# A change to a kernel

A Trainium2 kernel in raw Bass. Each change is traced through the code before it is run; then its result is given, and at the end why.

## The inputs

From the reference program:

~~~python
kernel_name = 'mk_seq_preln_d1_jaxref_r8_0c5eb3'
~~~

The reference program's inputs, by name, type and shape:

~~~text
L0_attn_x: float32 [32, 256, 128]
L0_attn_Wq: float32 [128, 128]
L0_attn_Wk: float32 [128, 128]
L0_attn_Wv: float32 [128, 128]
L0_attn_Wo: float32 [128, 128]
L0_ffn_gate_kernel: float32 [128, 16]
L0_ffn_gate_bias: float32 [16]
L0_ffn_w_gate: float32 [16, 128, 64]
L0_ffn_w_up: float32 [16, 128, 64]
L0_ffn_w_down: float32 [16, 64, 128]
L0_ffn_sw_gate: float32 [128, 128]
L0_ffn_sw_up: float32 [128, 128]
L0_ffn_sw_down: float32 [128, 128]
~~~

## The kernel

This version passes the check below. Parts that the changes do not touch are left out, as marked.

~~~python
from collections import namedtuple
from contextlib import ExitStack
import concourse.bass as bass
from concourse import mybir
F32 = mybir.dt.float32
F32R = mybir.dt.float32r
BF16 = mybir.dt.bfloat16
ALU = mybir.AluOpType
ACT = mybir.ActivationFunctionType
AX_X = mybir.AxisListType.X
P = 128
B, T, C = 32, 256, 128
H, D, W = 16, 8, 64
E, M = 16, 64
TOP_K, N_GROUP, TOPK_GROUP, ROUTE_SCALE = 4, 4, 2, 2.5
EPS = 1e-5
Q_SCALE = float(D) ** -0.5
GB = 2
NG = B // GB
TOK = GB * T
NT = TOK // P
Q = 32
NQ = T // Q
NSB = GB * NQ
HG = H // 4
KW = W + Q
NU = NSB // 2
NP = E // 2
NF = NP + 1
assert NU == NP == 8
STEPS = 8
LN1 = 3
XT = 4
QP, KP, VP, VB = 5, 6, 6, 7
SC = 8
TR = 9
PV = (12, 13, 16, 17)
OE = 13
OT, ON, OW = 14, 15, 16
LN2 = 17
XT2 = 19
LG = 24
RT = 24
CT = 27
SH = 25
FF = 28
SP_BUFS = 4
DN = 29
YE = 37
RING = (3, 6)
EARLY, POST, LATE, WEIGHTS = range(4)
USES = sorted([(stage % STEPS, place, stage) for place, stages in (
    (EARLY, (VP, LG)), (LATE, (XT, QP, KP, XT2, XT2 + 4, SH)),
    (POST, (OT, OT + 4, ON, ON + 4, OW, OW + 4, SH)), (WEIGHTS, (CT,)))
    for stage in stages])
assert len({use[:2] for use in USES}) == len(USES)
SPLIT = ((LATE, XT), (LATE, XT2), (LATE, XT2 + 4))
LOOP_FIRST, LOOP_END = 4, NG
LAST_SLOT = NG - 1 + YE // STEPS
Slot = namedtuple("Slot", "n par fixed pair")
Use = namedtuple("Use", "bank before high")
Group = namedtuple("Group", "n par fixed")
def at(slot, s, stage, stride=1, count=1):
    for k in range(count):
        d = stage + k * stride
        if d % STEPS == s:
            off = d // STEPS
            if slot.fixed and not 0 <= slot.n - off < NG:
                return None, 0
            return Group(slot.n - off, (slot.par + off) % 2, slot.fixed), k
    return None, 0
def shared_use(slot, s, place):
    def before(n, s, place):
        return [(b, stage) for m in range(n + 1) for a, b, stage in USES
                if 0 <= m - stage // STEPS < NG and (m < n or (a, b) < (s, place))]
    def counts(stages, bank):
        mine = stages[bank::2]
        return len(mine), sum(stage in SPLIT for stage in mine)
    stages = before(slot.n if slot.fixed else LOOP_FIRST + slot.par, s, place)
    bank = len(stages) % 2
    count, high = counts(stages, bank)
    if not slot.fixed:
        first, after = (counts(before(n, 0, 0), bank) for n in (LOOP_FIRST, LOOP_FIRST + 2))
        turns = slot.pair - LOOP_FIRST // 2
        count, high = turns * (after[0] - first[0]) + count, turns * (after[1] - first[1]) + high
    return Use(bank, count, high)
def filling(slot):
    return slot.fixed and slot.n < 3
def draining(slot):
    return slot.fixed and slot.n >= NG
def slot_before(slot):
    if slot.fixed:
        return Slot(slot.n - 1, 1 - slot.par, True, None)
    return Slot(slot.n - 1, 1 - slot.par, False, slot.pair - (slot.par == 0))
def turn(g):
    return (g.n - g.par) * 8 + 16
def spread_turn(g, k):
    return 32 * (g.n * (NP // SP_BUFS) + k // SP_BUFS + 1)
CONSTS = {"ident": P, "headrow": 4, "grouprow": HG, "headcol": 32, "lower": N_GROUP * N_GROUP,
          "band": 2 * KW, "ident4": P, "spreadq": 4 * P}
CONST_AT, CONST_COLS = {}, 0
for _name, _cols in CONSTS.items():
    CONST_AT[_name] = CONST_COLS
    CONST_COLS += _cols
KEPT = CONST_AT["band"]
WQ, WK, WV, WO, GK = 0, C, 2 * C, 3 * C, 4 * C
WG = GK + E
WU = WG + NF * P
W_COLS = WU + NF * P
LOADS, FFN_LOADS = 4, 6
PREPARE = 4
ORDER_PER_SLOT = 5
ROUTING_DVE, ROUTING_POOL = 8, 5
NO_SCORE, GROUP_IN = -3.0e38, 2.0 ** 60
def preln_block_kernel(nc, x, w_att, gate_b, w_gu, w_down, sw_down, consts, out):
    with ExitStack() as ctx:
        def sb(name, shape, dt=F32):
            return ctx.enter_context(nc.sbuf_tensor(name, shape, dt))
        def sem(name):
            return ctx.enter_context(nc.semaphore(name))
# ... lines 121 to 129 left out
        X = sb("X", [P, 2, NT, C])
# ... lines 131 to 158 left out
        OUT = sb("OUT", [P, 2, NT, C])
        xn2 = sb("xn2", [P, 2, C])
        x2_hi = sb("x2_hi", [P, 2, TOK], F32R)
# ... lines 162 to 175 left out
        comb = sb("comb", [P, NT, E])
        cT = sb("cT", [E, TOK])
        th = sb("th", [P, TOK])
        th_s = sb("th_s", [P, TOK])
        fa = sb("fa", [P, TOK])
        gate = sb("gate", [P, 2, TOK])
        tu = sb("tu", [P, 2, TOK])
        spread = sb("spread", [P, SP_BUFS, TOK])
        hh = sb("hh", [P, 2, TOK])
        hs = sb("hs", [P, TOK])
        gate2 = sb("gate2", [P, TOK])
# ... lines 187 to 190 left out
        weights_t = nc.dram_tensor("weights_by_expert", (2, E, TOK), F32, kind="Internal").ap()
        PS = ctx.enter_context(nc.psum_tensor("PS", [P, 8, 512], F32))
        def const(name, rows=P):
            at_ = CONST_AT[name]
            if at_ >= KEPT:
                return cst_stage[0:rows, at_ - KEPT:at_ - KEPT + CONSTS[name]]
            return cst[0:rows, at_:at_ + CONSTS[name]]
        ident = const("ident")
# ... lines 199 to 201 left out
        def by_lane(n):
            return stage[:, n:n + C].rearrange("p (g v d) -> p v g d", g=HG, v=4)
        def as_lanes(ap):
            return ap.rearrange("p (v g d) -> p v g d", v=4, g=HG)
        def tiles(ap):
            return ap.rearrange("p (n c) -> p n c", c=C)
        def blocks(ap):
            return ap.rearrange("p (a q) -> p a q", q=Q)
        def blocks2(ap):
            return ap.rearrange("p (c q) -> p c q", q=Q)
        def blocks3(ap):
            return ap.rearrange("p g (c q) -> p g c q", q=Q)
# ... lines 214 to 230 left out
        s_filled = [sem("shared0_filled"), sem("shared1_filled")]
        s_high = [sem("shared0_high_out"), sem("shared1_high_out")]
# ... lines 233 to 237 left out
        s_p = sem("probs_ready")
# ... lines 239 to 243 left out
        s_cb = sem("combine_ready")
        s_g = sem("gate_in_psum")
        s_u = sem("up_in_psum")
        s_th = sem("tanh_ready")
        s_spread = [sem(f"spread{n}_loaded") for n in range(SP_BUFS)]
        s_wt = sem("weights_by_expert_in_dram")
        s_gate = sem("gate_copied")
        s_ths = sem("shared_tanh_ready")
        s_tu = sem("up_taken")
        s_g2 = sem("weight_times_gate_ready")
        s_h = sem("hidden_ready")
        s_dn = sem("ffn_in_psum")
        s_y = sem("ffn_ready")
        def taken(eng, slot, s, place):
            use = shared_use(slot, s, place)
            eng.wait_ge(s_taken[use.bank], use.before + 1)
        def filled(eng, slot, s, place):
            use = shared_use(slot, s, place)
            eng.wait_ge(s_filled[use.bank], use.before + 1)
            return use.bank, PS[:, RING[use.bank], :]
        x_t = x.rearrange("(g n p) c -> g p n c", n=NT, p=P)
        out_t = out.rearrange("(g n p) c -> g p n c", n=NT, p=P)
        def run_slots(eng, body):
            for n in range(LOOP_FIRST):
                body(Slot(n, n % 2, True, None))
            with eng.Fori(LOOP_FIRST // 2, LOOP_END // 2) as pair_of_slots:
                body(Slot(pair_of_slots * 2, 0, False, pair_of_slots))
                body(Slot(pair_of_slots * 2 + 1, 1, False, pair_of_slots))
            for n in range(LOOP_END, LAST_SLOT + 1):
                body(Slot(n, n % 2, True, None))
        block = ctx.enter_context(nc.Block())
        @block.sync
        def _(sp):
# ... lines 277 to 281 left out
            sp.dma_start(wo[:, :], w_att[:, WO:WO + C]).then_inc(s_wf, 16)
            sp.dma_start(ffn_stage[:, 0:E], w_att[:, GK:WG]).then_inc(s_wf, 16)
            sp.dma_start(ffn_stage[:, E:W_COLS - GK], w_gu).then_inc(s_wf, 16)
            sp.dma_start(wd[:, 0:NP, :], w_down.rearrange("(j p) c -> p j c", p=P)).then_inc(s_wf, 16)
            sp.dma_start(wd[:, NP, :], sw_down).then_inc(s_wf, 16)
            sp.dma_start(bias_b[:, :], gate_b.partition_broadcast(P)).then_inc(s_wf, 16)
            def load_x(sl, g):
                if not (g.fixed and g.n < 2):
                    taken(sp, slot_before(sl), XT % STEPS, LATE)
                sp.dma_start(X[:, g.par, :, :], x_t[g.n]).then_inc(s_x[g.par], 16)
            def spread_out(g, k):
                for e in range(2):
                    sp.dma_start(spread[M * e:M * e + M, k % SP_BUFS, :],
                                 weights_t[g.par, 2 * k + e].partition_broadcast(M)
                                 ).then_inc(s_spread[k % SP_BUFS], 16)
            def slot(sl):
                if not (sl.fixed and not 0 < sl.n < NG):
                    load_x(sl, Group(sl.n, sl.par, sl.fixed))
                for s in range(STEPS):
# ... lines 301 to 312 left out
                    if g:
# ... lines 314 to 317 left out
                        sp.wait_ge(s_wt, 16 * g.n + 16)
                        for k in range(SP_BUFS):
                            spread_out(g, k)
                    g, n = at(sl, s, FF + 1, 1, NP - SP_BUFS)
                    if g:
                        sp.wait_ge(s_h, g.n * NP + n + 1)
                        spread_out(g, n + SP_BUFS)
                    g, _ = at(sl, s, YE)
                    if g:
                        sp.wait_ge(s_y, g.n + 1)
                        sp.dma_start(out_t[g.n], OUT[:, g.par, :, :]).then_inc(s_st[g.par], 16)
            run_slots(sp, slot)
            for par in range(2):
                sp.wait_ge(s_st[par], 16 * NG // 2)
        @block.gpsimd
        def _(pool):
# ... lines 334 to 340 left out
            def slot(sl):
                for s in range(STEPS):
                    if sl.fixed and sl.n == 1 and s == PREPARE:
                        pool.wait_ge(s_wf, 16 * FFN_LOADS)
                        nc.gpsimd.tensor_scalar(bias2[:, :], bias_b[:, :], 2.0, 1.0, ALU.mult,
                                                ALU.add).then_inc(s_pool, 1)
                        nc.gpsimd.tensor_scalar(w_hi[:, GK:W_COLS], ffn_stage[:, :], 1.0, 0.0, ALU.mult,
                                                ALU.add).then_inc(s_cst, 1)
                        pool.wait_ge(s_pool, 8)
                        pool.wait_ge(s_cst, 3)
                        tt(w_lo[:, GK:W_COLS], ffn_stage[:, :], w_hi[:, GK:W_COLS].bitcast(F32),
                           ALU.subtract).then_inc(s_cst, 1)
                    if sl.fixed and sl.n == 0 and s == LN1 + 1:
                        pool.wait_ge(s_w, 16 * LOADS)
                        nc.gpsimd.tensor_scalar(queryrow[:, :], headrow, Q_SCALE, 0.0, ALU.mult,
                                                ALU.add).then_inc(s_pool, 1)
                        tt(keyrow[:, :], grouprow[:, 0:2], grouprow[:, 2:4], ALU.add).then_inc(s_pool, 1)
                        for par in range(2):
                            ones = headcol.unsqueeze(1).broadcast_to([P, NSB * HG, 32])
                            tt(v_bd[:, par, :, :, 1, :].rearrange("p n g f -> p (n g) f"), ones, ones,
                               ALU.mult).then_inc(s_ones, 1)
                    g, k = at(sl, s, FF, 1, NP)
                    if g:
                        if not (g.fixed and g.n == 0 and k == 0):
                            pool.wait_ge(s_h, g.n * NP + k)
                        pool.wait_ge(s_gate, g.n * NP + k + 1)
                        pool.wait_ge(s_spread[k % SP_BUFS], spread_turn(g, k))
                        tt(gate2[:, :], gate[:, k % 2, :], spread[:, k % SP_BUFS, :], ALU.mult).then_inc(s_g2, 1)
                    g, k = at(sl, s, FF, 1, NP)
                    if g and not draining(sl):
                        pool.wait_ge(s_g2, g.n * NP + k + 1)
                        pool.wait_ge(s_tu, g.n * NP + k + 1)
                        tt(hh[:, k % 2, :], gate2[:, :], tu[:, k % 2, :], ALU.mult).then_inc(s_h, 1)
                    g, part = at(sl, s, RT + 2)
                    if g:
                        pool.wait_ge(s_rt, g.n * ROUTING_DVE + 8)
                        tt(kept[:, :, :], ms[:, :, 0:E], m_out[:, :, 0:E], ALU.subtract).then_inc(s_rp, 1)
                        pool.wait_ge(s_rp, g.n * ROUTING_POOL + 5)
                        tt(comb[:, :, :], kept[:, :, :], w_sum[:, :].unsqueeze(2).broadcast_to([P, NT, E]),
                           ALU.mult).then_inc(s_cb, 1)
                    g, part = at(sl, s, RT, 1, 2)
                    if g:
# ... lines 383 to 385 left out
                    if g and part == 0:
                        taken(pool, sl, s, EARLY)
                        tt(sc3, th_r[:, :].rearrange("p (n e) -> p n e", n=NT),
                           bias2[:, :].unsqueeze(1).broadcast_to(full), ALU.add).then_inc(s_rp, 1)
                        pool.wait_ge(s_rp, n0 + 1)
                        tt(pair[:, :, 0:3], s4[:, :, 0:3], s4[:, :, 1:4], ALU.add)
                        tt(pair[:, :, 3:5], s4[:, :, 0:2], s4[:, :, 2:4], ALU.add)
                        tt(pair[:, :, 5:6], s4[:, :, 0:1], s4[:, :, 3:4], ALU.add).then_inc(s_rp, 1)
                    if g and part == 1:
                        pool.wait_ge(s_rt, g.n * ROUTING_DVE + 4)
                        tt(g_in[:, :, :], gs[:, :, 0:N_GROUP], g_out[:, :, 0:N_GROUP], ALU.subtract).then_inc(s_rp, 1)
                        pool.wait_ge(s_rp, n0 + 3)
                        tt(ms[:, :, 0:E].rearrange("p n (g e) -> p n g e", e=4),
                           sc3.rearrange("p n (g e) -> p n g e", e=4),
                           g_in[:, :, :].unsqueeze(3).broadcast_to([P, NT, N_GROUP, 4]), ALU.mult).then_inc(s_rp, 1)
                    g, b = at(sl, s, LN2, 4, GB)
                    if g:
                        turns = g.n * GB + b
                        pool.wait_ge(s_mv2, turns + 1)
                        wide = [P, 2, C]
                        tt(ve2[:, :], mv2[:, :, 1], eps[:, 0:2], ALU.add).then_inc(s_rs2, 1)
                        if b == 1:
                            taken(pool, sl, XT2 % STEPS, LATE)
                        elif not (g.fixed and g.n == 0):
                            taken(pool, slot_before(sl), (XT2 + 4) % STEPS, LATE)
                        tt(xn2[:, :, :], H2[:, g.par, 2 * b:2 * b + 2, :], mv2[:, :, 0:1].broadcast_to(wide),
                           ALU.subtract).then_inc(s_xc2, 1)
# ... lines 413 to 416 left out
                        tt(xn2[:, :, :], xn2[:, :, :], rs2[:, :].unsqueeze(2).broadcast_to(wide),
                           ALU.mult).then_inc(s_xn2, 1)
                    g, _ = at(sl, s, LN1)
                    if g:
                        pool.wait_ge(s_mv1, g.n + 1)
                        wide = [P, NT, C]
                        tt(ve1[:, :], mv1[:, :, 1], eps[:, :], ALU.add).then_inc(s_rs1, 1)
                        tt(X[:, g.par, :, :], X[:, g.par, :, :], mv1[:, :, 0:1].broadcast_to(wide),
                           ALU.subtract).then_inc(s_xc, 1)
# ... lines 426 to 429 left out
                        tt(X[:, g.par, :, :], X[:, g.par, :, :], rs1[:, :].unsqueeze(2).broadcast_to(wide),
                           ALU.mult).then_inc(s_xn1, 1)
            run_slots(pool, slot)
        @block.scalar
        def _(act):
            def copy(dst, src, **kw):
                return nc.scalar.activation(dst, src, ACT.Copy, **kw)
            act.wait_ge(s_w, 16 * LOADS)
            copy(w_hi[:, WQ:WV], stage[:, WQ:WV])
            copy(as_lanes(w_hi[:, WV:WV + C]), by_lane(WV)).then_inc(s_cst, 1)
            def slot(sl):
                for s in range(STEPS):
                    g, _ = at(sl, s, LG)
                    if g:
                        side, bank = filled(act, sl, s, EARLY)
                        nc.scalar.activation(th_r[:, :], bank[:, 0:NT * E], ACT.Tanh,
                                             scale=0.5).then_inc(s_taken[side], 1)
                    g, k = at(sl, s, FF, 1, NP)
                    if g:
                        act.wait_ge(s_g, g.n * NP + k + 1)
                        nc.scalar.activation(th[:, :], PS[:, 4, :], ACT.Tanh, scale=0.5).then_inc(s_th, 1)
                        copy(gate[:, k % 2, :], PS[:, 4, :]).then_inc(s_gate, 1)
                    g, b = at(sl, s, ON, 4, GB)
                    if g:
                        side, bank = filled(act, sl, s, POST)
                        copy(oT[:, :], bank[:, 0:T]).then_inc(s_taken[side], 1)
                    g, b = at(sl, s, XT2, 4, GB)
                    if g:
                        side, bank = filled(act, sl, s, LATE)
                        copy(x2_hi[:, g.par, T * b:T * b + T], bank[:, 0:T]).then_inc(s_high[side], 1)
                    def between_halves():
                        g, _ = at(sl, s, CT)
                        if g:
                            side, bank = filled(act, sl, s, WEIGHTS)
                            if not (g.fixed and g.n == 0):
                                act.wait_ge(s_wt, 16 * g.n)
                            copy(cT[:, :], bank[0:E, :], scale=0.5 * ROUTE_SCALE).then_inc(s_taken[side], 1)
                        g, _ = at(sl, s, SH)
                        if g:
                            side, bank = filled(act, sl, s, POST)
                            nc.scalar.activation(th_s[:, :], bank, ACT.Tanh, scale=0.5).then_inc(s_ths, 1)
                    g, u = at(sl, s, SC, 1, NU)
                    if g and (u >= 2 or not (g.fixed and g.n == 0)):
                        act.wait_ge(s_pt, g.n * NU + u - 1)
                    for rows in range(2):
                        if g:
                            j0 = Q if u % 4 == 0 else 0
                            act.wait_ge(s_m, 2 * (g.n * NU + u) + rows + 1)
                            for n in range(4):
                                tt, e = divmod(n, 2)
                                ins = nc.scalar.activation(
                                    probs[:, u % 2, tt, 2 * rows + e, j0:KW], PS[:, rows, n * KW + j0:n * KW + KW],
                                    ACT.Exp, bias=neg_max[:, rows, n:n + 1])
                            ins.then_inc(s_p, 1)
                        if rows == 0:
                            between_halves()
                    g, b = at(sl, s, OE, 4, GB)
                    if g:
                        act.wait_ge(s_o_ps, g.n * GB + b + 1)
                        copy(o_f[:, :, :], PS[:, 2, :].rearrange("p (j q) -> p j q", j=2)).then_inc(s_o, 1)
                    g, _ = at(sl, s, XT)
                    if g:
                        side, bank = filled(act, sl, s, LATE)
                        copy(xT_hi[:, :], bank).then_inc(s_high[side], 1)
                    g, _ = at(sl, s, QP)
                    if g:
                        if g.fixed and g.n == 0:
                            act.wait_ge(s_pool, 7)
                        side, bank = filled(act, sl, s, LATE)
                        for v in range(4):
                            ins = copy(q_by_head[:, g.par, :, v, :], blocks(bank), scale=queryrow[:, v:v + 1])
                        ins.then_inc(s_taken[side], 1)
                    g, _ = at(sl, s, KP)
                    if g:
                        side, bank = filled(act, sl, s, LATE)
                        for e in range(2):
                            ins = copy(k_by_row[:, g.par, e, :], bank, scale=keyrow[:, e:e + 1])
                        ins.then_inc(s_taken[side], 1)
                    g, half = at(sl, s, VB, 1, 2)
                    if g:
                        if half == 0:
                            taken(act, slot_before(sl) if s == 0 else sl, VP % STEPS, EARLY)
                        for v in (2 * half, 2 * half + 1):
                            ins = copy(v_bd[:, g.par, :, :, 0, D * v:D * v + D].rearrange("p n g d -> p (n g) d"),
# ... lines 514 to 518 left out
        def _(dve):
            v_ = nc.vector
            order = {"before": 0, "done": 0}
            def link(sl, ins):
                order["done"] += 1
                ins.then_inc(s_dve, 1)
                loop = 0 if sl.fixed else (sl.n - LOOP_FIRST) * ORDER_PER_SLOT
                dve.wait_ge(s_dve, order["before"] + loop + order["done"])
            def split_low(dst, src, high):
                return v_.tensor_tensor(dst, src, high.bitcast(F32), ALU.subtract)
            def high_out(sl, s, place):
                use = shared_use(sl, s, place)
                dve.wait_ge(s_high[use.bank], use.high + 1)
                return use.bank, PS[:, RING[use.bank], :]
            def stats(sl, src, n, st, mv):
                for a in range(n):
                    ins = v_.bn_stats(st[:, a, :], src[:, a, :])
                link(sl, ins)
                v_.memset(holder[:, :], 0.0)
                for a in range(n):
                    ins = v_.bn_aggr(mv[:, a, :], st[:, a, :])
                return ins
            def routing(sl, s, place):
# ... lines 542 to 564 left out
                elif half == 1 and place == 4:
# ... lines 566 to 569 left out
                    ins.then_inc(s_rt, 1)
                elif half == 1 and place == 6:
                    dve.wait_ge(s_rt, n0 + 5)
                    v_.tensor_reduce(w_sum[:, :], m8[:, :, 0:1 + TOP_K], AX_X, ALU.add)
                    v_.memset(m8[:, :, 1 + TOP_K:9], NO_SCORE).then_inc(s_rt, 1)
                elif half == 1 and place == 7:
                    dve.wait_ge(s_rt, n0 + 6)
                    v_.memset(holder2[:, :], 0.0)
# ... lines 578 to 581 left out
            def slot(sl):
                order["done"] = 0 if sl.fixed or sl.par == 0 else order["done"]
                if not sl.fixed and sl.par == 1:
                    order["done"] = 0
                for s in range(STEPS):
# ... lines 587 to 593 left out
                                         as_lanes(w_hi[:, WV:WV + C].bitcast(F32)), ALU.subtract).then_inc(s_cst, 1)
                    def turn_probs():
                        g, u = at(sl, s, TR, 1, NU)
                        if g:
                            b, t0 = u // 4, 2 * (u % 4)
                            dve.wait_ge(s_p, 2 * (g.n * NU + u + 1))
                            c0 = 1 if u % 4 == 0 else 0
                            v_.transpose(probsT[:, b, :, t0:t0 + 2, c0:3, :].rearrange("p g t c q -> p t g (c q)"),
                                         probs[:, u % 2, :, :, c0 * Q:KW]).then_inc(s_pt, 1)
                    g, _ = at(sl, s, VP)
                    if g:
                        side, bank = filled(dve, sl, s, EARLY)
                        if not (g.fixed and g.n == 0):
                            dve.wait_ge(s_vb, g.n)
                        v_.transpose(v_keys[:, :, :, :].rearrange("p n g d -> p (n g d)"), bank
                                     ).then_inc(s_taken[side], 1)
                    g, k = at(sl, s, FF, 1, NP)
                    if g:
                        dve.wait_ge(s_th, g.n * NP + k + 1)
                        dve.wait_ge(s_u, g.n * NP + k + 1)
                        v_.scalar_tensor_tensor(tu[:, k % 2, :], th[:, :], 1.0, PS[:, 5, :], ALU.add,
                                                ALU.mult).then_inc(s_tu, 1)
                    g, u = at(sl, s, SC, 1, NU)
                    for rows in range(2):
                        if g:
                            j0 = Q if u % 4 == 0 else 0
                            dve.wait_ge(s_s, 2 * (g.n * NU + u) + rows + 1)
                            src = PS[:, rows, 0:4 * KW].rearrange("p (n k) -> p n k", n=4)
                            v_.tensor_reduce(neg_max[:, rows, :], src[:, :, j0:KW],
                                             AX_X, ALU.max, negate=True).then_inc(s_m, 1)
                    g, _ = at(sl, s, YE)
                    if g:
                        dve.wait_ge(s_dn, g.n + 1)
                        dve.wait_ge(s_cp[g.par], turn(g))
                        v_.tensor_tensor(OUT[:, g.par, :, :], tiles(PS[:, 7, :]), OUT[:, g.par, :, :],
                                         ALU.add).then_inc(s_y, 1)
                    for place in range(2, 8):
                        routing(sl, s, place)
                    g, b = at(sl, s, LN2, 4, GB)
                    if g:
                        taken(dve, sl, (OW + 4 * b) % STEPS, POST)
                        stats(sl, H2[:, g.par, 2 * b:2 * b + 2, :], 2, st2, mv2).then_inc(s_mv2, 1)
                    g, b = at(sl, s, OT, 4, GB)
                    if g:
                        side, bank = filled(dve, sl, s, POST)
                        o_t = bank.rearrange("p (a k v d) -> p a k v d", k=2, v=4, d=D)
                        link(sl, v_.reciprocal(o_rs[:, :, :], o_t[:, :, 1, :, 0]))
                        v_.tensor_tensor(o_n[:, :, :].rearrange("p n (a v d) -> p (n a) v d", v=4, d=D),
                                         o_t[:, :, 0, :, :],
                                         o_rs[:, :, :].unsqueeze(3).broadcast_to([P, 8, 4, D]),
                                         ALU.mult).then_inc(s_taken[side], 1)
                    g, b = at(sl, s, OW, 4, GB)
                    if g:
                        side, bank = filled(dve, sl, s, POST)
                        dve.wait_ge(s_x2[g.par], turn(g))
                        if b == 0 and not (g.fixed and g.n < 2):
                            dve.wait_ge(s_cp[g.par], turn(g) - 16)
                        v_.tensor_tensor(H2[:, g.par, 2 * b:2 * b + 2, :], tiles(bank[:, 0:T]),
                                         X2[:, g.par, 2 * b:2 * b + 2, :], ALU.add).then_inc(s_taken[side], 1)
                    g, b = at(sl, s, XT2, 4, GB)
                    if g:
                        side, bank = high_out(sl, s, LATE)
                        cols = slice(T * b, T * b + T)
                        split_low(x2_lo[:, g.par, cols], bank[:, 0:T], x2_hi[:, g.par, cols]).then_inc(s_taken[side], 1)
                    g, _ = at(sl, s, LN1)
                    if g:
# ... lines 660 to 663 left out
                    if g and draining(sl):
                        dve.wait_ge(s_g2, g.n * NP + k + 1)
                        dve.wait_ge(s_tu, g.n * NP + k + 1)
                        v_.tensor_tensor(hh[:, k % 2, :], gate2[:, :], tu[:, k % 2, :], ALU.mult).then_inc(s_h, 1)
                    g, _ = at(sl, s, SH)
                    if g:
                        side, bank = filled(dve, sl, s, POST)
                        dve.wait_ge(s_ths, g.n + 1)
                        v_.scalar_tensor_tensor(fa[:, :], th_s[:, :], 1.0, bank, ALU.add, ALU.mult
                                                ).then_inc(s_taken[side], 1)
                        taken(dve, sl, s, POST)
                        side, bank = filled(dve, sl, s, LATE)
                        ins = v_.scalar_tensor_tensor(hs[:, :], fa[:, :], 0.5, bank, ALU.mult, ALU.mult)
                        ins.then_inc(s_taken[side], 1)
                    g, _ = at(sl, s, XT)
                    if g:
                        side, bank = high_out(sl, s, LATE)
                        split_low(xT_lo[:, :], bank, xT_hi[:, :]).then_inc(s_taken[side], 1)
                if sl.fixed:
                    order["before"] += order["done"]
                else:
                    assert order["done"] == ORDER_PER_SLOT, order["done"]
                    if sl.par == 1:
                        order["before"] += (LOOP_END - LOOP_FIRST) * ORDER_PER_SLOT
            run_slots(dve, slot)
        @block.tensor
        def _(pe):
            mm = nc.tensor.matmul
            def exact3(dst, l_hi, l_lo, r_hi, r_lo):
                mm(dst, l_hi, r_hi, start=True, stop=False)
                mm(dst, l_lo, r_hi, start=False, stop=False)
                return mm(dst, l_hi, r_lo, start=False, stop=True)
            def w2(n, cols=C):
                return w_hi[:, n:n + cols], w_lo[:, n:n + cols]
            pe.wait_ge(s_w, 16 * LOADS)
            def gate_up(g, k):
                if not (g.fixed and g.n == 0 and k == 0):
                    pe.wait_ge(s_tu, g.n * NP + k)
                    pe.wait_ge(s_gate, g.n * NP + k)
                x2 = x2_hi[:, g.par, :], x2_lo[:, g.par, :]
                exact3(PS[:, 4, :], *w2(WG + P * k), *x2).then_inc(s_g, 1)
                exact3(PS[:, 5, :], *w2(WU + P * k), *x2).then_inc(s_u, 1)
            def hide(u, *halves):
                parts = ((0, 2, 1, 1, 1), (2, 4, 0, 2, 1)) if u % 4 == 0 else ((0, 4, 0, 0, 2),)
                for n0, n1, which, first, step in parts:
                    for rows in halves:
                        r = slice(64 * rows, 64 * rows + 64)
                        dst = PS[:, rows, 0:4 * KW].rearrange("p (n k) -> p n k", n=4)[:, n0:n1, :]
                        hidden = slice(first, KW // Q, step)
                        mm(blocks3(dst)[:, :, hidden, :], ident4[r, :],
                           blocks2(band[r, which, :])[:, hidden, :].unsqueeze(1).broadcast_to(
                               [64, n1 - n0, len(range(3)[hidden]), Q]),
                           start=(n0 == 0), stop=False, skip_group_check=True)
            def scores(g, u, rows, tt):
                t = 2 * (u % 4) + tt
                nk = min(KW, (t + 1) * Q)
                q1 = (u // 4) * T + (t + 1) * Q
                r = slice(64 * rows, 64 * rows + 64)
                dst = PS[:, rows, 2 * KW * tt:2 * KW * tt + 2 * KW].rearrange("p (e k) -> p e k", e=2)
                ins = mm(dst[:, :, KW - nk:KW],
                         q_by_head[r, g.par, q1 // Q - 1, :, :].rearrange("p v q -> p (v q)"),
                         k_by_row[r, g.par, :, q1 - nk:q1], start=False, stop=(tt == 1), skip_group_check=True)
                if tt == 1:
                    ins.then_inc(s_s, 1)
            def slot(sl):
                for s in range(STEPS):
                    if sl.fixed and sl.n == 0 and s == QP:
                        pe.wait_ge(s_cst, 2)
                    def free(place):
                        use = shared_use(sl, s, place)
                        if not (sl.fixed and use.before == 0):
                            pe.wait_ge(s_taken[use.bank], use.before)
                        return use.bank, PS[:, RING[use.bank], :]
                    g, _ = at(sl, s, VP)
                    if g:
                        side, bank = free(EARLY)
                        exact3(bank, *w2(WV), xT_hi[:, :], xT_lo[:, :]).then_inc(s_filled[side], 1)
                    g, _ = at(sl, s, LG)
                    if g:
                        side, bank = free(EARLY)
                        taken(pe, slot_before(sl), (XT2 + 4) % STEPS, LATE)
                        if g.fixed and g.n == 0:
                            pe.wait_ge(s_cst, 4)
                        for n in range(NT):
                            r = slice(P * n, P * n + P)
                            ins = exact3(bank[:, E * n:E * n + E], x2_hi[:, g.par, r], x2_lo[:, g.par, r],
                                         *w2(GK, E))
                        ins.then_inc(s_filled[side], 1)
                    g, k = at(sl, s, FF, 1, NP)
                    if g:
                        gate_up(g, k)
                    g, u = at(sl, s, SC, 1, NU)
                    if g:
                        if u == 0:
                            taken(pe, slot_before(sl), QP % STEPS, LATE)
                            taken(pe, slot_before(sl), KP % STEPS, LATE)
                        if filling(sl):
                            for rows in range(2):
                                if not (g.n == 0 and u == 0):
                                    pe.wait_ge(s_p, 2 * (g.n * NU + u) + rows - 1)
                                hide(u, rows)
                                scores(g, u, rows, 0)
                                scores(g, u, rows, 1)
                        else:
                            pe.wait_ge(s_p, 2 * (g.n * NU + u))
                            hide(u, 0, 1)
                            for tt in range(2):
                                for rows in range(2):
                                    scores(g, u, rows, tt)
                    for turn_, stage in enumerate(PV):
                        g, _ = at(sl, s, stage)
                        if not g:
                            continue
                        b, later = divmod(turn_, 2)
                        if turn_ == 0:
                            if g.fixed and g.n == 0:
                                pe.wait_ge(s_ones, 2)
                            pe.wait_ge(s_vb, g.n + 1)
                        if not later and not (g.fixed and g.n == 0 and b == 0):
                            pe.wait_ge(s_o, g.n * GB + b)
                        pe.wait_ge(s_pt, g.n * NU + 4 * b + (4 if later else 3))
                        for kb in range(4 * later, 4 * later + 4):
                            nq = min(3, NQ - kb)
                            for a in range(HG):
                                pt = probsT[:, b, a, :, :, :].rearrange("p t c q -> p (t c) q")
                                r0, c0 = 64 * (a % 2), T * (a // 2) + Q * kb
                                ins = mm(PS[r0:r0 + 64, 2, c0:c0 + Q * nq],
                                         v_bd[:, g.par, b * NQ + kb, a, :, :].rearrange("p k f -> p (k f)"),
                                         pt[:, 3 * kb + 2:3 * kb + 2 + 2 * nq - 1:2, :],
                                         start=(kb == 0 and a < 2), stop=(kb == NQ - 1), skip_group_check=True)
                        if later:
                            ins.then_inc(s_o_ps, 1)
                    g, b = at(sl, s, OT, 4, GB)
                    if g:
                        side, bank = free(POST)
                        pe.wait_ge(s_o, g.n * GB + b + 1)
                        for n in range(4):
                            half, j = divmod(n, 2)
                            ins = nc.tensor.transpose(bank[:, P * n:P * n + P], o_f[:, j, P * half:P * half + P], ident)
                        ins.then_inc(s_filled[side], 1)
                    g, b = at(sl, s, ON, 4, GB)
                    if g:
                        side, bank = free(POST)
                        taken(pe, sl, (s - 1) % STEPS, POST)
                        for half in range(2):
                            ins = nc.tensor.transpose(bank[:, P * half:P * half + P], o_n[:, half, :], ident)
                        ins.then_inc(s_filled[side], 1)
                    g, b = at(sl, s, OW, 4, GB)
                    if g:
                        side, bank = free(POST)
                        taken(pe, slot_before(sl) if s == 0 else sl, (s - 1) % STEPS, POST)
                        if g.fixed and g.n == 0 and b == 0:
                            pe.wait_ge(s_wf, 16 * FFN_LOADS)
                        for half in range(2):
                            r = slice(P * half, P * half + P)
                            ins = mm(bank[:, r], oT[:, r], wo[:, :], start=True, stop=True)
                        ins.then_inc(s_filled[side], 1)
                    g, _ = at(sl, s, SH)
                    if g:
                        x2 = x2_hi[:, g.par, :], x2_lo[:, g.par, :]
                        for place, n in ((POST, WG), (LATE, WU)):
                            side, bank = free(place)
                            exact3(bank, *w2(n + P * NP), *x2).then_inc(s_filled[side], 1)
                    g, _ = at(sl, s, QP)
                    if g:
                        side, bank = free(LATE)
                        taken(pe, sl, XT % STEPS, LATE)
                        exact3(bank, *w2(WQ), xT_hi[:, :], xT_lo[:, :]).then_inc(s_filled[side], 1)
                    g, _ = at(sl, s, KP)
                    if g:
                        side, bank = free(LATE)
                        exact3(bank, *w2(WK), xT_hi[:, :], xT_lo[:, :]).then_inc(s_filled[side], 1)
                    g, b = at(sl, s, XT2, 4, GB)
                    if g:
                        side, bank = free(LATE)
                        pe.wait_ge(s_xn2, g.n * GB + b + 1)
                        for n in range(2):
                            ins = nc.tensor.transpose(bank[:, P * n:P * n + P], xn2[:, n, :], ident)
                        ins.then_inc(s_filled[side], 1)
                    g, k = at(sl, s, DN, 1, NP)
                    if g:
                        if k == 0 and not (g.fixed and g.n == 0):
                            pe.wait_ge(s_y, g.n)
                        pe.wait_ge(s_h, g.n * NP + k + 1)
                        if k == 1:
                            taken(pe, sl, SH % STEPS, LATE)
                            for n in range(NT):
                                r = slice(P * n, P * n + P)
                                mm(PS[:, 7, r], hs[:, r], wd[:, NP, :], start=False, stop=False, skip_group_check=True)
                        for n in range(NT):
                            r = slice(P * n, P * n + P)
                            ins = mm(PS[:, 7, r], hh[:, k % 2, r], wd[:, k, :], start=(k == 0 and n == 0),
                                     stop=(k == NP - 1), skip_group_check=True)
                        if k == NP - 1:
                            ins.then_inc(s_dn, 1)
                    g, _ = at(sl, s, CT)
                    if g:
                        side, bank = free(WEIGHTS)
                        pe.wait_ge(s_cb, g.n + 1)
                        for n in range(NT):
                            ins = nc.tensor.transpose(bank[0:E, P * n:P * n + P], comb[:, n, :], ident)
                        ins.then_inc(s_filled[side], 1)
                    g, _ = at(sl, s, XT)
                    if g:
                        side, bank = free(LATE)
                        pe.wait_ge(s_xn1, g.n + 1)
                        for n in range(NT):
                            ins = nc.tensor.transpose(bank[:, P * n:P * n + P], X[:, g.par, n, :], ident)
                        ins.then_inc(s_filled[side], 1)
            run_slots(pe, slot)
def kernel(**inputs):
    import numpy as np
    import concourse.bacc as _bacc
    from concourse import mybir as _mybir
    from concourse.bass_utils import run_bass_kernel_spmd as _run
    a = {k[3:]: np.asarray(v) for k, v in inputs.items()}
    both = [np.concatenate([a[f"ffn_w_{n}"].transpose(1, 0, 2).reshape(C, E * M), a[f"ffn_sw_{n}"]], axis=1)
            for n in ("gate", "up")]
    lanes = np.arange(P)
    cst = np.zeros((P, CONST_COLS), np.float32)
    def put(name, value):
        cst[:value.shape[0], CONST_AT[name]:CONST_AT[name] + CONSTS[name]] = value.reshape(value.shape[0], -1)
    put("ident", np.eye(P))
    put("headrow", (lanes[:, None] // D) % 4 == np.arange(4))
    put("grouprow", lanes[:, None] // 32 == np.arange(HG))
# ... lines 889 to 893 left out
    put("ident4", np.tile(np.eye(Q), 4))
    put("lower", np.tile((np.arange(N_GROUP)[None, :] < np.arange(N_GROUP)[:, None]).reshape(1, -1), (P, 1)))
# ... lines 896 to 905 left out
    args = [nc.dram_tensor(k, v.shape, _mybir.dt.from_np(v.dtype), kind="ExternalInput").ap()
            for k, v in arrays.items()]
    out = nc.dram_tensor("out", (B * T, C), _mybir.dt.float32, kind="ExternalOutput").ap()
# ... lines 909 to 912 left out
~~~

## The check

Each version is built for the chip and then run in the instruction-level simulator with its race detector on. The run must end, and the outputs must be finite and agree with the reference within bounds. A version can fail by a data race, a semaphore race, a deadlock, NaN or inf, wrong values, a read of memory that it has not written, or a refusal by the build. The simulator fills memory that was never written with NaN and refuses most reads of bytes that still belong to an earlier tile.

## Change 1, to the kernel above

~~~diff
--- before.py
+++ after.py
@@ -88,6 +88,12 @@
     return slot.fixed and slot.n < 3
 def draining(slot):
     return slot.fixed and slot.n >= NG
+def scored(slot):
+    return slot.fixed and slot.n > NG
+def last(g):
+    return g.fixed and g.n == NG - 1
+def pair_bank(slot, k):
+    return 0 if scored(slot) and k % 2 == 0 else 4
 def slot_before(slot):
     if slot.fixed:
         return Slot(slot.n - 1, 1 - slot.par, True, None)
@@ -360,7 +366,7 @@
                             tt(v_bd[:, par, :, :, 1, :].rearrange("p n g f -> p (n g) f"), ones, ones,
                                ALU.mult).then_inc(s_ones, 1)
                     g, k = at(sl, s, FF, 1, NP)
-                    if g:
+                    if g and not last(g):
                         if not (g.fixed and g.n == 0 and k == 0):
                             pool.wait_ge(s_h, g.n * NP + k)
                         pool.wait_ge(s_gate, g.n * NP + k + 1)
@@ -447,8 +453,12 @@
                     g, k = at(sl, s, FF, 1, NP)
                     if g:
                         act.wait_ge(s_g, g.n * NP + k + 1)
-                        nc.scalar.activation(th[:, :], PS[:, 4, :], ACT.Tanh, scale=0.5).then_inc(s_th, 1)
-                        copy(gate[:, k % 2, :], PS[:, 4, :]).then_inc(s_gate, 1)
+                        if scored(sl):
+                            act.wait_ge(s_tu, g.n * NP + k)
+                        src = PS[:, pair_bank(sl, k), :]
+                        nc.scalar.activation(th[:, :], src, ACT.Tanh, scale=0.5).then_inc(s_th, 1)
+                        if not last(g):
+                            copy(gate[:, k % 2, :], src).then_inc(s_gate, 1)
                     g, b = at(sl, s, ON, 4, GB)
                     if g:
                         side, bank = filled(act, sl, s, POST)
@@ -609,9 +619,14 @@
                                      ).then_inc(s_taken[side], 1)
                     g, k = at(sl, s, FF, 1, NP)
                     if g:
+                        if last(g):
+                            dve.wait_ge(s_g, g.n * NP + k + 1)
+                            dve.wait_ge(s_spread[k % SP_BUFS], spread_turn(g, k))
+                            v_.tensor_tensor(gate2[:, :], PS[:, pair_bank(sl, k), :], spread[:, k % SP_BUFS, :],
+                                             ALU.mult).then_inc(s_g2, 1)
                         dve.wait_ge(s_th, g.n * NP + k + 1)
                         dve.wait_ge(s_u, g.n * NP + k + 1)
-                        v_.scalar_tensor_tensor(tu[:, k % 2, :], th[:, :], 1.0, PS[:, 5, :], ALU.add,
+                        v_.scalar_tensor_tensor(tu[:, k % 2, :], th[:, :], 1.0, PS[:, pair_bank(sl, k) + 1, :], ALU.add,
                                                 ALU.mult).then_inc(s_tu, 1)
                     g, u = at(sl, s, SC, 1, NU)
                     for rows in range(2):
@@ -696,13 +711,21 @@
             def w2(n, cols=C):
                 return w_hi[:, n:n + cols], w_lo[:, n:n + cols]
             pe.wait_ge(s_w, 16 * LOADS)
-            def gate_up(g, k):
-                if not (g.fixed and g.n == 0 and k == 0):
+            def gate_up(sl, g, k):
+                bank = pair_bank(sl, k)
+                if scored(sl):
+                    if bank == 0:
+                        pe.wait_ge(s_p, 2 * NG * NU)
+                    pe.wait_ge(s_tu, g.n * NP + k - 1)
+                    pe.wait_ge(s_gate, min(g.n * NP + k - 1, (NG - 1) * NP))
+                    if last(g) and k > 1:
+                        pe.wait_ge(s_g2, g.n * NP + k - 1)
+                elif not (g.fixed and g.n == 0 and k == 0):
                     pe.wait_ge(s_tu, g.n * NP + k)
                     pe.wait_ge(s_gate, g.n * NP + k)
                 x2 = x2_hi[:, g.par, :], x2_lo[:, g.par, :]
-                exact3(PS[:, 4, :], *w2(WG + P * k), *x2).then_inc(s_g, 1)
-                exact3(PS[:, 5, :], *w2(WU + P * k), *x2).then_inc(s_u, 1)
+                exact3(PS[:, bank, :], *w2(WG + P * k), *x2).then_inc(s_g, 1)
+                exact3(PS[:, bank + 1, :], *w2(WU + P * k), *x2).then_inc(s_u, 1)
             def hide(u, *halves):
                 parts = ((0, 2, 1, 1, 1), (2, 4, 0, 2, 1)) if u % 4 == 0 else ((0, 4, 0, 0, 2),)
                 for n0, n1, which, first, step in parts:
@@ -751,7 +774,7 @@
                         ins.then_inc(s_filled[side], 1)
                     g, k = at(sl, s, FF, 1, NP)
                     if g:
-                        gate_up(g, k)
+                        gate_up(sl, g, k)
                     g, u = at(sl, s, SC, 1, NU)
                     if g:
                         if u == 0:
~~~

### Trace

1. The hunks, in order.
 - Helpers: `scored(slot)` (fixed and n > 16), `last(g)` (fixed and n == 15), and `pair_bank` (0 or 4).
 - Pool: the `gate2` multiply is skipped for the last group, and its `s_h`, `s_gate` and `s_spread` waits go with it.
 - Scalar engine: adds a wait on `s_tu` in scored slots, reads `PS[:, pair_bank, :]`, and drops the `gate` copy and its `s_gate` increment for the last group.
 - Vector engine: for the last group it computes `gate2` from a PSUM bank and `spread`, with an `s_g2` increment; `tu` reads bank+1.
 - Tensor engine: `gate_up` takes `sl`, writes bank and bank+1, and has new waits on `s_p`, `s_tu`, `s_gate` and `s_g2`.
 - The call becomes `gate_up(sl, g, k)`.

2. Slots. FF = 28, so k 0..3 of group g run in slot g+3 at s 4..7, and k 4..7 in slot g+4 at s 0..3. Let i = 8·g + k. Scored slots are 17 (g13 k 4..7, g14 k 0..3), 18 (g14 k 4..7, g15 k 0..3) and 19 (g15 k 4..7). All are fixed, so `g.n` is an integer. `last(g)` is false inside the loop, where `g.fixed` is False, and `g and not last(g)` guards None.

3. Banks 0 and 1: can a pair overwrite scores still in use? SC = 8 puts group 15's scores in slot 16, u 0..7. Exp increments `s_p` twice per u, so the total is 2·16·8 = 256, which is `2 * NG * NU`. Each exp first waits `s_m`, so the reduction's read is finished too. The first bank-0 pair is slot 17, k = 4, and it waits for `s_p` >= 256. The wait can be met, because slot 16's work needs nothing from slot 17. The first matmul of each `exact3` has `start=True`, so old bits and data do not enter. This closes on the `s_p` line.

4. Reuse of a bank by pair i after pair i-2.
 - First trip, i = 108 (g13 k4): bank 0, covered by step 3.
 - i = 109: bank 4, previous user i = 107 in slot 16. The wait is `s_tu` >= 108, so `tu` 107 is finished, and it had waited on `s_th` 108, so the tanh is finished. `s_gate` >= 108 covers the copy.
 - Middle trip, i = 120 (g15 k0): bank 0, previous user 118. The waits are `s_tu` >= 119 and `s_gate` >= 119.
 - i = 121: previous user 119, the last copied gate. The waits are `s_tu` >= 120 and `s_gate` >= min(120, 120).
 - Last trip, i = 127: `s_gate` stays at 120, which is all it ever reaches; `s_g2` >= 126 covers the vector read of the gate bank by i = 125, and `s_tu` >= 126 covers the up bank.

 Every reader of the old pair is covered.

5. `th` has one buffer, and the tensor engine now runs one pair ahead. Could tanh i overwrite `th` while `tu` i-1 reads it? The added `act.wait_ge(s_tu, g.n * NP + k)` asks for i increments, which means `tu` 0..i-1. For 108 it asks for 108. Closed.

6. `gate[:, k % 2]` and `tu[:, k % 2]`: does running ahead break the double buffers? At FF step i the tensor queue has already passed the down-projection of i-2 in the previous step, and that waited `s_h` >= i-1, so `hh` i-2 is finished. `hh` i-2 had waited for `gate2` i-2. The signals `s_g` and `s_u` of pair i therefore come after both old reads. At a group boundary, DN k=7 is stage 36, the same step as the next group's FF k=0, so the chain goes on. `hh` is covered as well: the Trainium skill (TensorE: Matmul & The Clock Gate) says matmuls complete in program order, so `s_u` of i follows the down matmuls of i-2.

7. `s_g2` now has two sources. The pool gives increments 1..120 and the vector engine 121..128. Can a vector increment stand in for a pool one? The draining `hh` of i = 119 waits `s_g2` >= 120 on the vector queue before the vector engine issues `gate2` 120. (The line that binds `g, k` above this `hh` is left out.) All pool increments are in before that point, so no wait can be met by the wrong one.

8. `gate2` has one buffer: `gate2` i is written by the vector engine after `hh` i-1, on the same engine, has read it. The pool's `s_h` >= i wait is gone, and `s_g` of i only carries `hh` i-2. What orders the pair is vector queue order. The Trainium skill calls that queue strict FIFO and says the next operation does not start until the pipe empties; its warning there concerns reading after writing. The read after write is held by `dve.wait_ge(s_g2, g.n * NP + k + 1)` in front of `hh`. This holds as write-after-read in one queue.

9. `spread`: the vector engine waits `spread_turn`; for g15 k4 that is 32·(30+1+1) = 1024. Each load makes two DMAs of 16, and each buffer gets 2 loads per group, so 32 loads give 1024. Refills wait on `s_h`, which follows `hh` and so follows `gate2`. Operands: one PSUM and one SBUF tensor, fp32 `[128, 512]`, into SBUF; legal for the vector engine.

10. Cycles? Of the pairs before it, `gate_up` i needs `tu`, the `gate` copies and `gate2` up to i-2 at most. The scalar engine needs `tu` i-1. The vector engine needs `s_g` i before `gate2` i and then `s_th`, and nothing earlier on the scalar queue waits on that `tu`. The down-projection of i-1 follows `gate_up` i and needs `hh` i-1, whose inputs come from pair i-1. No cycle appears.

11. Readers of the gate bank in the last group, taking i = 122 (g15 k2, bank 0). The scalar engine runs `act.wait_ge(s_g, 123)`, `act.wait_ge(s_tu, 122)`, then `nc.scalar.activation(th[:, :], src, ACT.Tanh, ...)` on `PS[:, 0, :]`. The vector engine runs `dve.wait_ge(s_g, 123)`, waits on `s_spread`, then multiplies `PS[:, pair_bank(sl, k), :]`, again bank 0, all 128 partitions and 512 columns. Does anything order the two reads? The vector engine's `s_th` wait comes after the multiply, and the scalar engine does not wait on `s_g2`. `s_tu` 122 belongs to the previous pair and so does not order them. Both start off the same `s_g` increment.

12. Does an unordered read with a read matter? The Trainium skill (PSUM) says two engines on one bank and quadrant in the same cycle collide, scalar read with vector read included, with `PSUM_COLLISION` and mostly wrong data. Before the change bank 4 was read only by the scalar engine, and the vector engine read bank 5. The other shared banks are handed over by `s_m`, `s_high` or `s_ths` before the second engine reads. This new pair has no handover, for all eight k of group 15. The finding is a PSUM bank conflict between tanh and the `gate2` multiply.

13. Weighing. Bank reuse, counts, semaphore sources and single buffers close. The fault left is step 11, unordered on every schedule and likely to overlap in time, because both engines wake on `s_g`. If only conflicts involving a write are reported, the values would come out right and the version would pass. The forecast is a data race by PSUM bank conflict, with doubt over whether two reads are reported.

Verdict before the run: it fails with a data race (chance of passing: 40 in 100).

### Result

The version failed with a data race.

~~~text
PsumBankConflict: PSUM bank conflict (core 0): DVE READ(PS) and the earlier Activation READ(PS) both use PSUM bank 0, partitions 0-31, and nothing orders them: the earlier instruction is Activation instruction #1587 and engine DVE is only synchronized with Activation instructions through #1586.
Prior Instruction I-2093 : ACT Activation wait:S[up_taken]>=120 out=[dt.float32@th_set:[[512, 128], [1, 512]]] in=[dt.float32@PS_set:[[4096, 128], [1, 512]], 0, 0.5, 0] func=ActivationFunctionType.Tanh  update:S[tanh_ready]++1
Current Instruction I-3405 : DVE TensorTensor wait:S[spread0_loaded]>=992 out=[dt.float32@gate2_set:[[512, 128], [1, 512]]] in=[dt.float32@PS_set:[[4096, 128], [1, 512]], dt.float32@spread_set:[[2048, 128], [1, 512]]] op=AluOpType.mult  update:S[weight_times_gate_ready]++1
~~~

## Trying a fix

Step 11 found this fault. The message shows its first trip, g15 k0 on bank 0: `up_taken` >= 120 belongs to the Activation tanh, `spread0_loaded` >= 992, `spread_turn` for n=15, k=0, to the DVE multiply. That multiply must wait for this tanh's `s_th`.

~~~diff
--- before.py
+++ after.py
@@ -621,5 +621,5 @@
                     if g:
                         if last(g):
-                            dve.wait_ge(s_g, g.n * NP + k + 1)
+                            dve.wait_ge(s_th, g.n * NP + k + 1)
                             dve.wait_ge(s_spread[k % SP_BUFS], spread_turn(g, k))
                             v_.tensor_tensor(gate2[:, :], PS[:, pair_bank(sl, k), :], spread[:, k % SP_BUFS, :],
~~~

The multiply now follows the tanh on every one of the last eight pairs, and that tanh itself waited for `s_g`, so the matmul stays ordered before both reads. Tanh i needs only `s_tu` of pair i-1, issued earlier on the vector queue, so no cycle arises. Counts are unchanged. The remaining risk is a later fault hidden by the first: the single `gate2` buffer rests on queue order alone. Chance of passing: 87 in 100.

The patched version failed with a data race.

~~~text
RaceCondition: Single-core race (core 0)
WRITE(gate2) without proper synchronization with prior op READ(gate2) which is DVE instruction #1441, but this WRITE is only synchronized with DVE instructions through #1440.
Prior Instruction I-3411 : DVE TensorTensor wait:S[up_taken]>=121 out=[dt.float32@hh_set:[[1024, 128], [1, 512]]] in=[dt.float32@gate2_set:[[512, 128], [1, 512]], dt.float32@tu_set:[[1024, 128], [1, 512]]] op=AluOpType.mult  update:S[hidden_ready]++1
Current Instruction I-3414 : DVE TensorTensor wait:S[spread1_loaded]>=992 out=[dt.float32@gate2_set:[[512, 128], [1, 512]]] in=[dt.float32@PS_set+2048:[[4096, 128], [1, 512]], dt.float32@spread_set+512:[[2048, 128], [1, 512]]] op=AluOpType.mult  update:S[weight_times_gate_ready]++1
~~~

### A second try, on top of the first

The first fault is gone, and a second that it hid now shows: step 8's claim is false for this check. In the prior line, `up_taken` >= 121 marks the `hh` multiply of pair 120 (g15 k0). In the current line, `spread1_loaded` >= 992 is 32·(30+0+1), so k=1: it marks the `gate2` multiply of pair 121. DVE is ordered only through #1440, and `hh` 120 is #1441; queue order does not count as completion. The change moved the multiply to DVE and dropped the pool's `pool.wait_ge(s_h, g.n * NP + k)`. A repair must restore that order on DVE. Waiting for `s_h` >= 8·15+k requires `hh` 0 to i-1, the last reader included. Inside `if last(g)` it covers all eight pairs; the other groups keep the pool's wait.

~~~diff
--- before.py
+++ after.py
@@ -622,4 +622,5 @@
                         if last(g):
                             dve.wait_ge(s_th, g.n * NP + k + 1)
+                            dve.wait_ge(s_h, g.n * NP + k)
                             dve.wait_ge(s_spread[k % SP_BUFS], spread_turn(g, k))
                             v_.tensor_tensor(gate2[:, :], PS[:, pair_bank(sl, k), :], spread[:, k % SP_BUFS, :],
~~~

The wait asks for i increments, and all come from `hh` multiplies issued earlier, so it can be met without a later instruction and closes no cycle. It orders the `gate2` write after its last read, and successive `s_h` and `s_g2` increments of the last group after one another. No count changes. What remains is a further hidden fault late in group 15, for example on `tu` or a reused bank, which the recount shows covered. Chance of passing: 88 in 100.

The patched version passed the check.

The run confirms the two waits together; the patched version was not run on a chip. Run two shows that `s_th` removes the first report, and the last run shows that the added `s_h` wait removes the second. The patch cures the fault and gives up the overlap of the `gate2` multiply with its own tanh.

## Why change 1 failed

Two rules decide the case. The first comes from the message and the Trainium skill (PSUM): two engines must not touch one bank and quadrant at once, reads against reads included. Two waits on the same `s_g` increment order each read after the matmul and neither read against the other.

The second comes from the second run: the check does not take a place in the vector queue as the completion of an earlier instruction. For the check, a vector write over bytes that an earlier vector instruction reads needs a wait that can pass only after that reader is done, or an explicit drain between them.

Before the change the scalar engine alone read bank 4, its tanh and its copy in one queue, and the pool's `s_h` wait stood in front of the `gate2` write.

The result on a chip could be wrong: by the same skill page overlapping reads raise `PSUM_COLLISION` and mostly return wrong data (not run). For the `gate2` order, no run here shows whether a chip would break it without the `s_h` wait.

The trace in hindsight. Step 11 decided the first fault, with step 12 supplying the rule. The message names k0 where step 11 took k2; step 12 had covered all eight k. The result settles the doubt in step 13: two reads are reported. Step 8 closed wrongly: "This holds as write-after-read in one queue" is refuted by the second run, so step 13's "single buffers close" and "The fault left is step 11" fall too. Step 8 also left out that, by the page it cites, a next operation that is not held starts earlier. The patched version adds the missing order. Step 7 leaned on a left-out line that binds `g, k`, and said so; the verdict did not rest on it. The second try's "issued earlier" rests on that line too.

To carry over. When a change lets a second engine access a PSUM bank, check that a wait orders it against the first engine's accesses to the same bank and quadrant, even where both only read and both wait for the matmul. When work moves to another engine, carry over each wait whose order is still needed and which no other wait keeps, also where queue order seems to replace it.
